# A change to a kernel

A Trainium2 kernel in raw Bass. Each change is traced through the code before it is run; then its result is given, and at the end why.

## The inputs

The reference program's inputs, by name, type and shape:

~~~text
L0_attn_x: float32 [16, 256, 128]
L0_attn_Wq: float32 [128, 128]
L0_attn_Wk: float32 [128, 128]
L0_attn_Wv: float32 [128, 128]
L0_attn_Wbeta: float32 [128, 4]
L0_attn_Wo: float32 [128, 128]
L0_attn_g_norm: float32 [32]
L0_ffn_W_r: float32 [128, 128]
L0_ffn_W_k: float32 [128, 128]
L0_ffn_W_v: float32 [128, 128]
L0_ffn_mu_r: float32 [128]
L0_ffn_mu_k: float32 [128]
L1_attn_Wq: float32 [8, 16, 128, 64]
L1_attn_bq: float32 [8, 16, 64]
L1_attn_Wk: float32 [8, 16, 128, 64]
L1_attn_bk: float32 [8, 16, 64]
L1_attn_Wv: float32 [8, 16, 128, 64]
L1_attn_bv: float32 [8, 16, 64]
L1_attn_Wo: float32 [8, 1024, 128]
L1_attn_bo: float32 [8, 128]
L1_attn_ln1_s: float32 [8, 128]
L1_attn_ln1_b: float32 [8, 128]
L1_attn_W1: float32 [8, 128, 512]
L1_attn_b1: float32 [8, 512]
L1_attn_W2: float32 [8, 512, 128]
L1_attn_b2: float32 [8, 128]
L1_attn_ln2_s: float32 [8, 128]
L1_attn_ln2_b: float32 [8, 128]
L1_ffn_weight: float32 [128, 128]
L1_ffn_ln_gamma: float32 [128]
L1_ffn_ln_beta: float32 [128]
L2_attn_Wq: float32 [128, 128]
L2_attn_bq: float32 [128]
L2_attn_Wk: float32 [128, 128]
L2_attn_bk: float32 [128]
L2_attn_Wv: float32 [128, 128]
L2_attn_bv: float32 [128]
L2_ffn_wi_w: float32 [512, 128]
L2_ffn_wo_w: float32 [128, 512]
L2_ffn_lora_As: float32 [8, 16, 128]
L2_ffn_lora_Bs: float32 [8, 512, 16]
L2_ffn_top_k_indices: int32 [2]
L2_ffn_top_k_values: float32 [2]
L3_attn_Wq: float32 [128, 128]
L3_attn_bq: float32 [128]
L3_attn_Wk: float32 [128, 128]
L3_attn_bk: float32 [128]
L3_attn_Wv: float32 [128, 128]
L3_attn_bv: float32 [128]
L3_attn_Wpos: float32 [128, 128]
L3_attn_Wout: float32 [128, 128]
L3_attn_bout: float32 [128]
L3_attn_u_bias: float32 [16, 8]
L3_attn_v_bias: float32 [16, 8]
L3_attn_ln_gamma: float32 [128]
L3_attn_ln_beta: float32 [128]
L3_ffn_w_gate: float32 [352, 128]
L3_ffn_w_up: float32 [352, 128]
L3_ffn_w_down: float32 [128, 352]
~~~

## The kernel

This version passes the check below. Parts that the changes do not touch are left out, as marked.

~~~python
import math
from contextlib import ExitStack
import concourse.bass as bass
import numpy as np
from concourse import mybir
F32 = mybir.dt.float32
I32 = mybir.dt.int32
BF16 = mybir.dt.bfloat16
ALU = mybir.AluOpType
ACT = mybir.ActivationFunctionType
AX = mybir.AxisListType
P = 128
B, T, D = 16, 256, 128
QT = 4
GT = QT * P
G = B * T // GT
# ... lines 17 to 61 left out
    def __init__(self, sem, per=1, credit=0, base=0):
        self.sem, self.per, self.credit, self.base = sem, per, credit, base
    def wait(self, eng, t, k=None):
        eng.wait_ge(self.sem, t * self.per + ((self.per if k is None else k) + self.credit + self.base))
    def wait_free(self, eng, t, k=None):
        eng.wait_ge(self.sem, t * self.per + ((self.per if k is None else k) + self.base))
# ... lines 68 to 73 left out
        self.sem, self.ev, self.at = ev.sem, ev, at
    def wait(self, eng, t, b=None):
        self.ev.wait(eng, t, self.at[(b or len(self.at)) - 1])
def over_groups(eng, parts, gate=None, opening=None):
    most = max(lag for lag, _ in parts)
    first = most + most % 2
    def slot(s):
        if s == most and gate:
            gate()
# ... lines 83 to 89 left out
    if most == first and gate:
        gate()
# ... lines 92 to 119 left out
def macaron(nc, A, out, stages=STAGES):
    ctx = ExitStack()
    with ctx:
# ... lines 123 to 128 left out
        def ev(name, per=1, credit=0, by=None, after=None):
            old = evs.get(after)
            if old:
                e = Ev(old.sem, per, credit, old.ended(G * stages.count(after_stage[after[:2]])) - credit)
            else:
                e = Ev(sem(name), per, credit)
                if credit:
                    grants.append((by, e))
            evs[name] = e
            return e
# ... lines 139 to 141 left out
            def scratch(name, shape):
                size = math.prod(shape[1:])
                at = taken.get(stage, 0)
                taken[stage] = at + size
                assert taken[stage] <= ARENA, (stage, name, taken[stage])
                a = arena[0:shape[0], at:at + size]
                if len(shape) > 2:
                    dims = "abcd"[:len(shape) - 1]
                    a = a.rearrange(f"p ({' '.join(dims)}) -> p {' '.join(dims)}", **dict(zip(dims, shape[1:])))
                return a
# ... lines 152 to 161 left out
        xn = sb("xn", [P, 2, QT, D])
# ... lines 163 to 183 left out
        def second_ln(n, eps, rep, apply_scale=None):
            def stats_dve(g, u):
                ln_applied.wait(nc.vector, g + n * G)
                for q in range(QT):
                    last = nc.vector.bn_stats(stats2[:, u, q, :], xn[:, u, q, :])
# ... lines 189 to 194 left out
            def rstd_pool(g, u):
                ln2_stats.wait(nc.gpsimd, g + rep * G)
                apart(nc.gpsimd)
                nc.gpsimd.tensor_scalar(rstd2[:, u, :], meanvar2[:, u, :, 1], eps, 1.0, ALU.add, ALU.mult)\
# ... lines 199 to 202 left out
            def apply_dve(g, u):
                ln2_rstd.wait(nc.vector, g + rep * G)
                xt_psum.wait_free(nc.vector, g + n * G)
                for q in range(QT):
                    last = nc.vector.tensor_scalar(zn[:, u, q, :], xn[:, u, q, :], meanvar2[:, u, q, 0:1],
                                                   rstd2[:, u, q:q + 1], ALU.subtract, ALU.mult)
# ... lines 209 to 215 left out
            return stats_dve, rstd_pool, apply_dve, transpose_pe
        def ln_steps(n, eps, src=None):
            def t(g):
                return g + n * G
            def stats_dve(g, u):
# ... lines 221 to 230 left out
            def rstd_pool(g, u):
                ln_stats.wait(nc.gpsimd, t(g))
                apart(nc.gpsimd)
                nc.gpsimd.tensor_scalar(rstd[:, u, :], meanvar[:, u, :, 1], eps, 1.0, ALU.add, ALU.mult)\
# ... lines 235 to 238 left out
            def apply_dve(g, u):
                ln_rstd.wait(nc.vector, t(g))
                xt_psum.wait_free(nc.vector, t(g))
                for q in range(QT):
                    last = nc.vector.tensor_scalar(xn[:, u, q, :], tile(g, q), meanvar[:, u, q, 0:1],
                                                   rstd[:, u, q:q + 1], ALU.subtract, ALU.mult)
                last.then_inc(ln_applied.sem, 1)
            def transpose_pe(g, u):
                ln_applied.wait(nc.tensor, t(g))
                xt_ready.wait_free(nc.tensor, t(g))
                for q in range(QT):
                    last = nc.tensor.transpose(bank[:, u, q * P:(q + 1) * P], xn[:, u, q, :], ident)
                last.then_inc(xt_psum.sem, 1)
            def copy_act(g, u):
                xt_psum.wait(nc.scalar, t(g))
                nc.scalar.activation(xT[:, u, :, 1:1 + T],
                                     bank[:, u, :].rearrange("p (s t) -> p s t", s=NQ), ACT.Copy)\
                    .then_inc(xt_ready.sem, 1)
            return stats_dve, rstd_pool, apply_dve, transpose_pe, copy_act
# ... lines 258 to 261 left out
        def gate(eng, n):
            if n:
                return lambda: x_written.wait(eng, n * G - 1)
            return None
# ... lines 266 to 296 left out
        def ffn0(n, rep):
            stats_dve, rstd_pool, apply_dve, transpose_pe, copy_act = ln_steps(n, 1e-5)
            def rk_pe(g, u):
# ... lines 300 to 302 left out
                for q in range(QT):
                    prev = xT[:, u, q // TQ, (q % TQ) * P:(q % TQ + 1) * P]
                    dst = bank[:, 2 + u, q * D:(q + 1) * D]
                    nc.tensor.matmul(dst, xT_tile(u, q), wr_now[:], start=True, stop=False)
                    nc.tensor.matmul(dst, prev, wr_prev[:], start=False, stop=True)
                dst = bank[:, 4 + u, :].rearrange("p (s t) -> p s t", s=NQ)
                nc.tensor.matmul(dst, wk_now[:], xT[:, u, :, 1:1 + T], start=True, stop=False)
                nc.tensor.matmul(dst, wk_prev[:], xT[:, u, :, 0:T], start=False, stop=True)\
# ... lines 311 to 328 left out
            def add_dve(g, u):
# ... lines 330 to 336 left out
                nc.vector.scalar_tensor_tensor(tiles(g), rv, 0.5, tiles(g), ALU.mult, ALU.add)\
                    .then_inc(x_written.sem, 1)
            programs["vector"].append(lambda e: over_groups(e, [(0, stats_dve), (1, apply_dve), (4, add_dve)]))
            programs["gpsimd"].append(lambda e: over_groups(e, [(0, rstd_pool)]))
            programs["tensor"].append(lambda e: over_groups(e, [(0, transpose_pe), (1, rk_pe), (2, v_pe)], gate(e, n)))
            programs["scalar"].append(lambda e: over_groups(e, [(0, copy_act), (1, act)], gate(e, n)))
# ... lines 343 to 350 left out
        if "ffn1" in used:
# ... lines 352 to 373 left out
            def ffn1_weights_dve(dve):
                nc.vector.tensor_reduce(w1s[:, 0:1], w1[:], AX.X, ALU.add, apply_absolute_value=True)\
                    .then_inc(f1_wsum, 1)
                dve.wait_ge(f1_wall, 1)
                steps = [
                    lambda: nc.vector.tensor_scalar(w1s[:, 1:2], w1s[:, 1:2], 1.0 / (P * P), None, ALU.mult),
                    lambda: nc.vector.tensor_scalar(w1s[:, 2:3], w1s[:, 1:2], 1e-5, None, ALU.add),
                    lambda: nc.vector.reciprocal(w1s[:, 3:4], w1s[:, 2:3]),
                    lambda: nc.vector.tensor_scalar(w1q[:], w1[:], w1s[:, 3:4], MAGIC, ALU.mult, ALU.add),
                    lambda: nc.vector.tensor_scalar(w1q[:], w1q[:], MAGIC, 1.0, ALU.subtract, ALU.min),
                    lambda: nc.vector.tensor_scalar(w1q[:], w1q[:], -1.0, None, ALU.max),
                ]
                for i, step in enumerate(steps):
                    step().then_inc(f1_wq, 1)
                    dve.wait_ge(f1_wq, i + 1)
            def ffn1_weights_pool(pool):
                pool.wait_ge(f1_wsum, 1)
                nc.gpsimd.partition_all_reduce(w1s[:, 1:2], w1s[:, 0:1], P, bass.bass_isa.ReduceOp.add)\
# ... lines 392 to 395 left out
        def ffn1(n, rep):
            stats_dve, rstd_pool, apply_dve, _, _ = ln_steps(n, 1e-5)
            stats2_dve, rstd2_pool, apply2_dve, transpose_pe = second_ln(n, 1e-3, ln2_reps[0])
            ln2_reps[0] += 1
            def affine_act(g, u):
                xt_psum.wait(nc.scalar, g + n * G)
                apart(nc.scalar)
                nc.scalar.activation(f1_all[:, bass.ds(g * GT, GT)], bank[:, u, :], ACT.Identity,
                                     bias=gb1[:, 1:2], scale=gb1[:, 0:1]).then_inc(xt_ready.sem, 1)
# ... lines 405 to 408 left out
            def scale_dve(dve):
# ... lines 410 to 412 left out
                steps = [
# ... lines 414 to 418 left out
                for i, step in enumerate(steps):
                    step().then_inc(f1_scale, 1)
# ... lines 421 to 441 left out
            def add_dve(g, u):
                f1_psum.wait(nc.vector, g + rep * G)
                nc.vector.scalar_tensor_tensor(tiles(g), bank[:, 2 + u, :].rearrange("p (q d) -> p q d", q=QT),
                                               f1_s[:, 4:5], tiles(g), ALU.mult, ALU.add)\
                    .then_inc(x_written.sem, 1)
            programs["vector"] += [
                lambda e: over_groups(e, [(0, stats_dve), (1, apply_dve), (1, stats2_dve), (2, apply2_dve),
                                          (3, max_dve)]),
                scale_dve,
                lambda e: over_groups(e, [(0, quant_dve), (2, add_dve)])]
            programs["gpsimd"] += [lambda e: over_groups(e, [(0, rstd_pool), (1, rstd2_pool)]), scale_pool]
            programs["tensor"] += [lambda e: over_groups(e, [(0, transpose_pe)]),
                                   lambda e: over_groups(e, [(0, product_pe)], gate(e, n))]
            programs["scalar"].append(lambda e: over_groups(e, [(0, affine_act)], gate(e, n)))
        FF2, FB2, EXPERTS, RANK = 512, 4, 8, 16
        if "ffn2" in used:
# ... lines 458 to 489 left out
            def ffn2_weights_dve(dve):
# ... lines 491 to 499 left out
                for k in range(2):
                    last = nc.vector.tensor_tensor(wk2[:, k, :], wiT[:], bank[:, 2 + k, :], ALU.add)
# ... lines 502 to 510 left out
        def ffn2(n, rep):
            stats_dve, rstd_pool, apply_dve, transpose_pe, copy_act = ln_steps(n, 1e-5)
# ... lines 513 to 528 left out
            def relu_dve(g, u):
                s = g + rep * G
                f2_psum.wait_free(nc.vector, s)
                for f in range(FB2):
# ... lines 533 to 537 left out
                    nc.vector.scalar_tensor_tensor(f2_h[:, u, f, :], f2_a[:, f % 2, :], topv[:, 0:1],
                                                   f2_b[:, f % 2, :], ALU.mult, ALU.add).then_inc(f2_sum.sem, 1)
# ... lines 540 to 549 left out
            def add_dve(g, u):
                f2_psum.wait(nc.vector, g + rep * G)
                nc.vector.scalar_tensor_tensor(tiles(g), bank[:, 6 + u, :].rearrange("p (q d) -> p q d", q=QT),
                                               0.5, tiles(g), ALU.mult, ALU.add).then_inc(x_written.sem, 1)
            programs["vector"].append(lambda e: over_groups(
                e, [(0, stats_dve), (1, apply_dve), (3, relu_dve), (4, add_dve)]))
            programs["gpsimd"].append(lambda e: over_groups(e, [(0, rstd_pool)]))
            programs["tensor"].append(lambda e: over_groups(
                e, [(0, transpose_pe), (1, up_pe), (2, down_pe)], gate(e, n)))
            programs["scalar"].append(lambda e: over_groups(e, [(0, copy_act), (1, relu_act)], gate(e, n)))
        FF3 = 352
        BLOCK = 16
        F3B = [(b * P, min(P, FF3 - b * P)) for b in range(-(-FF3 // P))]
        def fp4_steps(src, dst, scale, inv, v, m, nb):
            blocks = lambda a: a.rearrange("p (n k) -> p n k", k=BLOCK)
            spread = lambda a: a.unsqueeze(2).to_broadcast([a.shape[0], nb, BLOCK])
            return [
                lambda: nc.vector.tensor_reduce(scale, blocks(src), AX.X, ALU.max, apply_absolute_value=True),
                lambda: nc.vector.tensor_scalar(scale, scale, 1.0 / 6.0, 1e-12, ALU.mult, ALU.max),
                lambda: nc.vector.reciprocal(inv, scale),
                lambda: nc.vector.tensor_scalar(inv, inv, 1.0 - 2.0 ** -23, None, ALU.mult),
                lambda: nc.vector.tensor_tensor(blocks(v), blocks(src), spread(inv), ALU.mult),
                lambda: nc.vector.tensor_scalar(m.bitcast(I32), v.bitcast(I32), 0x7F800000, None, ALU.bitwise_and),
                lambda: nc.vector.tensor_scalar(m, m, 1.0, 1.5 * 2.0 ** 22, ALU.max, ALU.mult),
                lambda: nc.vector.tensor_tensor(v, v, m, ALU.add),
                lambda: nc.vector.tensor_tensor(v, v, m, ALU.subtract),
# ... lines 576 to 581 stand in the diff
            wg = sb("wg", [P, len(F3B), D])
            wu = sb("wu", [P, len(F3B), D])
            for i, (r0, rows) in enumerate(F3B):
                loads.append((wg[0:rows, i, :], A["L3_ffn_w_gate"][r0:r0 + rows, :]))
                loads.append((wu[0:rows, i, :], A["L3_ffn_w_up"][r0:r0 + rows, :]))
            wd = load("wd", [P, FF3], A["L3_ffn_w_down"])
            wgT, wuT = sb("wgT", [P, FF3]), sb("wuT", [P, FF3])
            wdT = sb("wdT", [P, len(F3B), D])
            for i, (r0, rows) in enumerate(F3B):
                turns += [(wg[0:rows, i, :], [(wgT[:, r0:r0 + rows], None)]),
                          (wu[0:rows, i, :], [(wuT[:, r0:r0 + rows], None)]),
                          (wd[:, r0:r0 + rows], [(wdT[0:rows, i, :], None)])]
            f3_scale = scratch("f3_scale", [P, NBH])
            f3_inv = scratch("f3_inv", [P, NBH])
# ... lines 596 to 609 stand in the diff
            f3_turned = ev("f3_turned", per=len(F3B), credit=2 * len(F3B), by="tensor")
            f3_copied = ev("f3_copied", per=len(F3B), credit=2, by="scalar")
            f3_psum = ev("f3_psum", credit=2, by="tensor")
            def ffn3_weights_dve(dve):
                k = 0
                jobs = [(w[0:rows, i, :], rows, D) for w in (wg, wu) for i, (_, rows) in enumerate(F3B)]
                for w, rows, cols in jobs + [(wd[:], P, FF3)]:
                    nb = cols // BLOCK
                    for step in fp4_steps(w, w, f3_scale[0:rows, 0:nb], f3_inv[0:rows, 0:nb],
                                          f3_v[0:rows, 0:cols], f3_m[0:rows, 0:cols], nb):
                        step().then_inc(f3_wstep, 1)
                        k += 1
                        dve.wait_ge(f3_wstep, k)
            prepare_first.append(ffn3_weights_dve)
        def ffn3(n, rep):
            stats_dve, rstd_pool, apply_dve, _, copy_act = ln_steps(n, 1e-5)
# ... lines 626 to 638 stand in the diff
                for q in range(QT):
                    last = nc.tensor.transpose(bank[:, u, q * P:(q + 1) * P], f3_xq[:, u, q, :], ident)
                last.then_inc(xt_psum.sem, 1)
            def up_pe(g, u):
                s = g + rep * G
                xt_ready.wait(nc.tensor, g + n * G)
                if n and isinstance(g, int) and g == 0:
                    x_written.wait(nc.tensor, n * G - 1)
                for q in range(QT):
                    f3_act.wait_free(nc.tensor, s, q + 1)
# ... lines 649 to 651 left out
            def silu_act(g, u):
                s = g + rep * G
                if n and isinstance(g, int) and g == 0:
                    x_written.wait(nc.scalar, n * G - 1)
                f3_mul.wait_free(nc.scalar, s)
                for q in range(QT):
                    f3_up.wait(nc.scalar, s, q + 1)
                    nc.scalar.activation(f3_silu[:, u, q, :], bank[:, 2 + 2 * (q % 2), 0:FF3], ACT.Silu)
                    nc.scalar.activation(f3_upc[:, u, q, :], bank[:, 3 + 2 * (q % 2), 0:FF3], ACT.Copy)\
                        .then_inc(f3_act.sem, 1)
            def quant_h_dve(g, u):
                s = g + rep * G
                f3_act.wait(nc.vector, s)
# ... lines 665 to 677 stand in the diff
                f3_hstep.wait(nc.tensor, s)
                for i, (r0, rows) in enumerate(F3B):
                    f3_copied.wait_free(nc.tensor, s, i + 1)
                    if i == 0:
                        x_written.wait(nc.tensor, t - 1)
                    for q in range(QT):
                        last = nc.tensor.transpose(bank[0:rows, 6 + i % 2, q * P:(q + 1) * P],
                                                   f3_hq[:, u, q, r0:r0 + rows], ident)
                    last.then_inc(f3_turned.sem, 1)
                f3_copied.wait(nc.tensor, s)
                for q in range(QT):
                    for i, (r0, rows) in enumerate(F3B):
# ... lines 690 to 692 left out
                last.then_inc(f3_psum.sem, 1)
            def copy_h_act(g, u):
                s = g + rep * G
                f3_psum.wait_free(nc.scalar, s)
                for i, (r0, rows) in enumerate(F3B):
                    f3_turned.wait(nc.scalar, s, i + 1)
                    nc.scalar.activation(f3_hT[0:rows, u, i, :], bank[0:rows, 6 + i % 2, :], ACT.Copy)\
                        .then_inc(f3_copied.sem, 1)
            def add_dve(g, u):
                f3_psum.wait(nc.vector, g + rep * G)
# ... lines 703 to 714 stand in the diff
            wk2a = load("wk2a", [P, P], A["L2_attn_Wk"])
            wv2 = load("wv2", [P, P], A["L2_attn_Wv"])
            rows2 = sb("rows2", [1, 3, P])
            for i, b in enumerate("qkv"):
                loads.append((rows2[:, i, :], A[f"L2_attn_b{b}"].rearrange("(a d) -> a d", a=1)))
            a2_w = sb("a2_w", [P, 2, P])
            a2_wr = sb("a2_wr", [P, 2, P])
            a2_wv = sb("a2_wv", [P, P])
            a2_rowr = sb("a2_rowr", [1, 2, P])
            a2_b = sb("a2_b", [P, 2])
# ... lines 725 to 747 left out
            def attn2_weights_dve(dve):
                for src, dst in ((a2_w, a2_wr), (rows2, a2_rowr)):
                    pairs = lambda a: a[:, 0:2, :].rearrange("p w (f two) -> p w f two", two=2)
                    a, b = pairs(src), pairs(dst)
                    nc.vector.tensor_tensor(b[:, :, :, 0], a[:, :, :, 0], a[:, :, :, 1], ALU.subtract)
                    last = nc.vector.tensor_tensor(b[:, :, :, 1], a[:, :, :, 1], a[:, :, :, 0], ALU.add)
# ... lines 754 to 766 left out
        def attn2(n, rep):
            stats_dve, rstd_pool, apply_dve, transpose_pe, copy_act = ln_steps(n, 1e-5)
            SC = 0.125
            def proj_pe(g, u):
# ... lines 771 to 777 left out
                for q in range(QT):
                    dst = bank[:, 4, q * D:(q + 1) * D]
                    nc.tensor.matmul(dst, xT_tile(u, q), a2_wv[:], start=True, stop=False)
                    last = nc.tensor.matmul(dst, ones[0:1, :], rows2[:, 2, :], start=False, stop=True)
                last.then_inc(a2_proj.sem, 1)
            def rope_dve(g, u):
                s = g + rep * G
                for i in range(2):
                    a2_proj.wait(nc.vector, s, i + 1)
                    nc.vector.scalar_tensor_tensor(
                        a2_qk[:, u, i, :].rearrange("p (s t) -> p s t", s=NQ),
                        bank[:, 2 + i, :].rearrange("p (s t) -> p s t", s=NQ), a2_b[:, i:i + 1],
                        table[:, C_ROPE:C_ROPE + T].unsqueeze(1).to_broadcast([P, NQ, T]),
                        ALU.add, ALU.mult).then_inc(a2_qkr.sem, 1)
            def v_act(g, u):
                s = g + rep * G
                a2_proj.wait(nc.scalar, s)
                nc.scalar.activation(a2_v[:, u, :, :].rearrange("p q d -> p (q d)"), bank[:, 4, :], ACT.Copy)\
# ... lines 796 to 823 left out
            def softmax_dve(g, u):
# ... lines 825 to 840 left out
                for q in range(QT):
                    b, i = q // TQ, q % TQ
                    last = nc.vector.scalar_tensor_tensor(tile(g, q), bank[:, 5 + b, i * D:(i + 1) * D],
                                                          a2_inv[:, q:q + 1], tile(g, q), ALU.mult, ALU.add)
                last.then_inc(x_written.sem, 1)
            def exp_act(g, u):
                s = g + rep * G
                for b in range(NQ):
                    a2_negd.wait(nc.scalar, s, b + 1)
                    for i in range(TQ):
                        q = b * TQ + i
                        last = nc.scalar.activation(a2_p[:, q, :], bank[:, 5 + b, i * T:(i + 1) * T], ACT.Exp,
                                                    bias=a2_neg[:, q:q + 1], scale=SC,
                                                    accum_out=a2_sum[:, q:q + 1])
                    last.then_inc(a2_pr.sem, 1)
            programs["vector"].append(lambda e: over_groups(
                e, [(0, stats_dve), (1, apply_dve), (3, rope_dve), (4, softmax_dve)]))
            programs["gpsimd"].append(lambda e: over_groups(e, [(0, rstd_pool)]))
            programs["tensor"].append(lambda e: over_groups(
                e, [(0, transpose_pe), (1, proj_pe), (2, attend_pe)], gate(e, n)))
            programs["scalar"].append(lambda e: over_groups(
                e, [(0, copy_act), (1, v_act), (2, exp_act)], gate(e, n)))
        H0, DK0 = 4, 32
        if "attn0" in used:
            scratch = stage_memory("attn0")
            w0 = sb("w0", [P, 3 * D + H0])
            for i, k in enumerate(("Wq", "Wk", "Wv")):
# ... lines 868 to 948 left out
        def attn0(n, rep):
            stats_dve, rstd_pool, apply_dve, transpose_pe, copy_act = ln_steps(n, 1e-5)
# ... lines 951 to 973 left out
            def keep_act(g):
# ... lines 975 to 978 left out
                for q in range(QT):
                    b = bank[:, 3 - q % 2, :]
                    a0_proj.wait(nc.scalar, g, q + 1)
                    nc.scalar.activation(a0_raw[:, q, :], b[:, 0:3 * D], ACT.Copy)
# ... lines 983 to 985 left out
            def squares_dve(g):
                a0_kept.wait(nc.vector, g)
                nc.vector.tensor_reduce(a0_rn[:], a0_sq.rearrange("p q (h k) -> p (q h) k", k=DK0),
                                        AX.X, ALU.add).then_inc(a0_ss.sem, 1)
# ... lines 990 to 992 left out
            def values_pool(g):
# ... lines 994 to 998 left out
                for q in range(QT):
                    last = nc.gpsimd.tensor_tensor(heads(a0_vb[:, g % 2, q, :]), heads(a0_raw[:, q, 2 * D:3 * D]),
                                                   a0_beta[:, q, :].unsqueeze(2).to_broadcast([P, H0, DK0]), ALU.mult)
                last.then_inc(a0_vbd.sem, 1)
            def unit_dve(g):
# ... lines 1004 to 1006 left out
                for q in range(QT):
                    rn = a0_rn[:, q * 2 * H0:(q + 1) * 2 * H0].unsqueeze(2).to_broadcast([P, 2 * H0, DK0])
# ... lines 1009 to 1011 left out
                for q in range(QT):
                    last = nc.vector.tensor_tensor(heads(a0_kb[:, q, :]), heads(a0_qk[:, q, D:2 * D]),
                                                   a0_beta[:, q, :].unsqueeze(2).to_broadcast([P, H0, DK0]), ALU.mult)
                last.then_inc(a0_ready.sem, 1)
            def turn_pe(g):
                a0_ready.wait(nc.tensor, g)
                for i, src in enumerate((a0_qk[:, :, 0:D], a0_qk[:, :, D:2 * D], a0_kb[:, :, :])):
# ... lines 1019 to 1023 left out
            def turn_act(g):
                if g >= 3:
                    a0_p["o"].wait(nc.scalar, g - 3)
                for i in range(3):
                    a0_turned.wait(nc.scalar, g, i + 1)
                    nc.scalar.activation(a0_T[:, g % 3, i, :], bank[:, 2 + i % 2, :], ACT.Copy)\
                        .then_inc(a0_tcopied.sem, 1)
            def heads_act(i, done):
                def fn(g):
# ... lines 1033 to 1038 left out
                    for h in range(H0):
                        last = nc.scalar.activation(a0_Z[blk(h), h, :], a0_T[blk(h), g % 3, i, :], ACT.Copy)
# ... lines 1041 to 1064 left out
            def agram_act(g):
                for j in range(QT):
# ... lines 1067 to 1069 left out
                    nc.scalar.activation(a0_A[:, g % 2, j, :, :], four(bank[:, 3 - j % 2, :]), ACT.Copy)\
                        .then_inc(a0_acopied.sem, 1)
            def mask_dve(g):
                for j in range(QT):
# ... lines 1074 to 1076 left out
                    nc.vector.tensor_tensor(a0_QK[:, j, :, :], four(bank[:, 3 - j % 2, :]),
                                            table[:, C_UPPER_EQ:C_UPPER_EQ + P].unsqueeze(1).to_broadcast([P, H0, P]),
                                            ALU.mult).then_inc(a0_masked.sem, 1)
            def diag_dve(g):
# ... lines 1081 to 1083 left out
                for k in range(P // DK0):
                    m = table[blk(k), C_UPPER + k * DK0:C_UPPER + (k + 1) * DK0]
                    last = nc.vector.tensor_tensor(
                        a0_diag[blk(k), :, :],
                        a0_A[blk(k), g % 2, :, :, blk(k)].rearrange("p q h c -> p (q h) c"),
                        m.unsqueeze(1).to_broadcast([DK0, QT * H0, DK0]), ALU.mult)
                last.then_inc(a0_diagd.sem, 1)
            def substitute_dve(rows):
                def fn(g):
# ... lines 1093 to 1102 left out
                    for r in rows:
# ... lines 1104 to 1107 left out
                        nc.vector.tensor_tensor(
                            prod, a0_As[:, r * DK0 + r:(r + 1) * DK0].unsqueeze(1).to_broadcast([P, DK0 // 2, m]),
                            xs[:, :, r:DK0], ALU.mult).then_inc(a0_sub.sem, 1)
                        a0_sub.wait(nc.vector, g, k + 1)
                        nc.vector.tensor_reduce(xs[:, :, r], prod, AX.X, ALU.add, negate=True)\
# ... lines 1113 to 1144 left out
            def spread_act(g):
                nc.scalar.wait_ge(a0_xloaded, 16 * (g + 1))
                for k, at in ((0, 0), (2, 1)):
                    last = nc.scalar.activation(a0_I02[blk(k), :, blk(at)], a0_Ic[blk(k), :, :], ACT.Copy)
                last.then_inc(a0_spread.sem, 1)
                a0_icd.wait(nc.scalar, g)
                for k in range(P // DK0):
                    nc.scalar.activation(a0_It[blk(k), :, blk(k)], a0_Itc[blk(k), :, :], ACT.Copy)
                for k in range(2):
                    last = nc.scalar.activation(a0_I64[blk(k), :, blk(k)], a0_Ic[blk(k), :, :], ACT.Copy)
# ... lines 1155 to 1157 left out
            def ax5_pe(b):
                def fn(g):
# ... lines 1160 to 1163 left out
                    for m, i in enumerate(each(b)):
# ... lines 1165 to 1169 left out
            def x5_act(b):
                def fn(g):
                    a0_p["x5"].wait(nc.scalar, g, b + 1)
                    src = first_bank(b).rearrange("p (s c) -> p s c", c=64)
                    for j in range(2):
                        last = nc.scalar.activation(a0_X5[blk(2 * j + 1), of_seq(b), blk(j)],
                                                    src[blk(2 * j), :, blk(j)], ACT.Copy)
                    last.then_inc(a0_c["x5"].sem, 1)
                return fn
            def i21_pe(b):
                def fn(g):
# ... lines 1181 to 1184 left out
                    for m, i in enumerate(each(b)):
# ... lines 1186 to 1189 left out
            def i21_act(b):
                def fn(g):
                    a0_p["i21"].wait(nc.scalar, g, b + 1)
                    src = second_bank(b)[:, 0:TQ * H0 * DK0].rearrange("p (s c) -> p s c", c=DK0)
                    nc.scalar.activation(a0_I64[blk(1), of_seq(b), blk(0)], src[0:DK0, :, :], ACT.Copy, scale=-1.0)\
                        .then_inc(a0_c["i21"].sem, 1)
                return fn
            def it5_pe(b):
                def fn(g):
                    for m, i in enumerate(each(b)):
# ... lines 1200 to 1206 left out
            def it5_act(b):
                def fn(g):
                    a0_p["it5"].wait(nc.scalar, g, b + 1)
                    src = first_bank(b).rearrange("p (s c) -> p s c", c=64)
                    for j in range(2):
                        last = nc.scalar.activation(a0_It[blk(2 * j), of_seq(b), blk(2 * j + 1)],
                                                    src[blk(j), :, blk(j)], ACT.Copy, scale=-1.0)
                    last.then_inc(a0_c["it5"].sem, 1)
                return fn
            def x6_pe(b):
                def fn(g):
                    a0_c["i21"].wait(nc.tensor, g, b + 1)
                    for m, i in enumerate(each(b)):
# ... lines 1220 to 1224 left out
            def x6_act(b):
                def fn(g):
                    a0_p["x6"].wait(nc.scalar, g, b + 1)
                    src = second_bank(b).rearrange("p (s c) -> p s c", c=64)
                    nc.scalar.activation(a0_X6[64:P, of_seq(b), :], src[0:64, :, :], ACT.Copy)\
                        .then_inc(a0_c["x6"].sem, 1)
                return fn
            def it6_pe(b):
                def fn(g):
                    a0_c["it5"].wait(nc.tensor, g, b + 1)
                    a0_c["x6"].wait(nc.tensor, g, b + 1)
                    for m, i in enumerate(each(b)):
# ... lines 1237 to 1240 left out
            def it6_act(b):
                def fn(g):
                    a0_p["it6"].wait(nc.scalar, g, b + 1)
                    src = first_bank(b).rearrange("p (s c) -> p s c", c=64)
                    nc.scalar.activation(a0_It[0:64, of_seq(b), 64:P], src[0:64, :, :], ACT.Copy, scale=-1.0)\
                        .then_inc(a0_c["it6"].sem, 1)
                return fn
            def err_pe(b, c):
                def fn(g):
# ... lines 1250 to 1254 left out
                    dst = first_bank(b) if c else second_bank(b)
                    for h in range(H0):
                        rhs = a0_r[:, b, blk(h)] if c else a0_vb[:, g % 2, b * TQ, blk(h)]
                        last = nc.tensor.matmul(dst[:, blk(h)], a0_It[:, (b * TQ + c) * H0 + h, :], rhs,
# ... lines 1259 to 1261 left out
            def err_act(b, c):
                def fn(g):
# ... lines 1264 to 1267 left out
                    nc.scalar.activation(a0_err[:, b, c, :], src[:, 0:D], ACT.Copy)\
# ... lines 1269 to 1276 left out
            def state_act(b):
                def fn(g):
                    a0_p["S"].wait(nc.scalar, g, b + 1)
                    for h in range(H0):
                        last = nc.scalar.activation(a0_S[blk(h), b, blk(h)], first_bank(b)[blk(h), blk(h)], ACT.Copy)
# ... lines 1282 to 1292 left out
            def rest_act(b):
                def fn(g):
                    a0_p["r"].wait(nc.scalar, g, b + 1)
                    nc.scalar.activation(a0_r[:, b, :], second_bank(b)[:, 0:D], ACT.Copy, scale=-1.0)\
                        .then_inc(a0_c["r"].sem, 1)
                return fn
            def o_pe(b):
                def fn(g):
# ... lines 1301 to 1304 left out
                    dst = second_bank(b)
                    for h in range(H0):
                        nc.tensor.matmul(dst[:, blk(h)], a0_QK[:, q0, h, :], a0_err[:, b, 0, blk(h)],
                                         start=True, stop=True)
                    nc.tensor.matmul(dst[:, D:2 * D], a0_T[:, g % 3, 0, q1 * P:(q1 + 1) * P], a0_S[:, b, :],
                                     start=True, stop=False)
                    for h in range(H0):
                        last = nc.tensor.matmul(dst[:, D + h * DK0:D + (h + 1) * DK0], a0_QK[:, q1, h, :],
# ... lines 1313 to 1315 left out
            def o_act(b):
                def fn(g):
# ... lines 1318 to 1321 left out
                    nc.scalar.activation(a0_o[:, b * TQ:(b + 1) * TQ, :],
                                         second_bank(b)[:, 0:TQ * D].rearrange("p (q d) -> p q d", q=TQ), ACT.Copy)\
# ... lines 1324 to 1326 left out
            def square_out_dve(g):
# ... lines 1328 to 1332 left out
                nc.vector.tensor_reduce(a0_orn[:], by_head(a0_os[:]), AX.X, ALU.add).then_inc(a0_osq.sem, 1)
            def out_pool(g):
                a0_osq.wait(nc.gpsimd, g)
                apart(nc.gpsimd)
                nc.gpsimd.tensor_scalar(a0_orn[:], a0_orn[:], 1.0 / DK0, 1e-5, ALU.mult, ALU.add)\
# ... lines 1338 to 1341 left out
            def norm_out_dve(g):
                a0_ornd.wait(nc.vector, g)
                nc.vector.tensor_tensor(by_head(a0_o[:]), by_head(a0_o[:]),
                                        a0_orn[:].unsqueeze(2).to_broadcast([P, QT * H0, DK0]), ALU.mult)\
# ... lines 1346 to 1353 left out
            def out_act(g):
                a0_oturned.wait(nc.scalar, g)
                a0_p["o"].wait(nc.scalar, g)
                nc.scalar.activation(a0_oT[:], bank[:, g % 2, :], ACT.Copy).then_inc(a0_ocopied.sem, 1)
# ... lines 1358 to 1364 left out
            def add_dve(g):
                a0_out.wait(nc.vector, g)
                nc.vector.tensor_tensor(tiles(g), bank[:, 1 - g % 2, :].rearrange("p (q d) -> p q d", q=QT), tiles(g),
                                        ALU.add).then_inc(x_written.sem, 1)
# ... lines 1369 to 1374 left out
            def both(step):
                return [(3, step(b)) for b in range(NQ)]
# ... lines 1377 to 1385 left out
            def program_act(e):
                e.wait_ge(a0_zeroed, 1)
                over_slots(
# ... lines 1389 to 1392 left out
                    + [(0, with_parity(copy_act))] + both(lambda b: err_act(b, 1)) + both(o_act)
# ... lines 1394 to 1491 left out
        def attn1(n, rep):
            stats_dve, rstd_pool, apply_dve, transpose_pe, _ = ln_steps(n, 1e-5)
# ... lines 1494 to 1498 left out
            def first_act(g, u):
                xt_psum.wait(nc.scalar, g + n * G)
                apart(nc.scalar)
                nc.scalar.activation(zT_of(g), bank[:, 0, :], ACT.Copy).then_inc(xt_ready.sem, 1)
# ... lines 1503 to 1538 left out
            def steps(layer):
# ... lines 1540 to 1676 left out
                def back_act(i):
                    def fn(g, u):
                        t = turn(g)
                        lns[i]["back"].wait(nc.scalar, t)
                        if i == 0:
                            lns[1]["in"].wait_free(nc.scalar, t)
                            nc.scalar.activation(a1_x1[:, u, :], bank[:, 0, :], ACT.Identity, bias=bd1[:, 2:3],
                                                 scale=bd1[:, 1:2]).then_inc(a1_x1d.sem, 1)
                        else:
                            apart(nc.scalar)
                            nc.scalar.activation(zT_of(g), bank[:, 0, :], ACT.Identity, bias=bd1[:, 5:6],
                                                 scale=bd1[:, 4:5]).then_inc(a1_zt.sem, 1)
# ... lines 1689 to 1750 left out
                def norm_act(i):
                    def fn(g, u):
                        t, e = turn(g), lns[i]
                        e["rstd"].wait(nc.scalar, t)
                        for q in range(QT):
                            last = nc.scalar.activation(a1_xn[:, i, q, :], bank[:, 0, q * P:(q + 1) * P], ACT.Identity,
                                                        scale=a1_rs[:, i, q:q + 1], bias=a1_nm[:, i, q:q + 1])
# ... lines 1758 to 1867 left out
            def fin_dve(g, u):
                a1_f_turned.wait(nc.vector, g)
                nc.vector.tensor_tensor(tiles(g), bank[:, 2 + u, :].rearrange("p (q d) -> p q d", q=QT), tiles(g),
                                        ALU.add).then_inc(x_written.sem, 1)
# ... lines 1872 to 1877 left out
            def program_act(e):
# ... lines 1879 to 1894 left out
                def bias_y(layer):
# ... lines 1896 to 1898 left out
                    nc.scalar.activation(bd1[:, 0:1], cols_d[:, bass.ds(layer, 1)], ACT.Copy).then_inc(a1_bias_y, 1)
# ... lines 1900 to 1911 left out
                def bias_h2(layer):
# ... lines 1913 to 1915 left out
                    nc.scalar.activation(bd1[:, 3:6], per_d(3, 3, layer), ACT.Copy).then_inc(a1_bias_h2, 1)
# ... lines 1917 to 1948 left out
        if "attn3" in used:
# ... lines 1950 to 2028 left out
            def attn3_weights_dve(dve):
# ... lines 2030 to 2034 left out
                nc.vector.scalar_tensor_tensor(a3_shift[:], table[:, C_HEAD:C_HEAD + H3], bcol3[:, 2:3], a3_shift[:],
                                               ALU.mult, ALU.subtract).then_inc(a3_shifted, 1)
# ... lines 2037 to 2044 left out
            def split_weights(src, rest, split, made, pool):
# ... lines 2046 to 2048 left out
                nc.gpsimd.tensor_tensor(rest, src, split[:, 0, 0, :], ALU.subtract).then_inc(made, 1)
# ... lines 2050 to 2052 left out
                nc.gpsimd.tensor_tensor(split[:, 0, 2, :], rest, split[:, 0, 1, :], ALU.subtract).then_inc(made, 1)
# ... lines 2054 to 2084 left out
        def attn3(n, rep):
            stats_dve, rstd_pool, apply_dve, _, _ = ln_steps(n, 1e-5)
# ... lines 2087 to 2089 left out
            def affine_act(g, u):
                xt_psum.wait(nc.scalar, g + n * G)
                nc.scalar.activation(xT[:, u, :, 1:1 + T], bank[:, u, :].rearrange("p (s t) -> p s t", s=NQ),
                                     ACT.Identity, bias=gb3[:, 1:2], scale=gb3[:, 0:1]).then_inc(xt_ready.sem, 1)
            def home(u, b, tail=False):
                return bank[:, u if (b == 1) != tail else 1 - u, :]
            def proj_pe(b):
                def fn(g, u):
# ... lines 2098 to 2107 left out
                    for j in range(TQ):
                        dst = home(u, b)[:, j * D:(j + 1) * D]
# ... lines 2110 to 2123 left out
            def rest_dve(b, ks):
                def fn(g, u):
                    s = g + rep * G
                    a3_x1.wait(nc.vector, s, 2 * (b + 1))
                    for k in ks:
                        a3_x3.wait_free(nc.vector, s, 2 * b + k + 1)
                        nc.vector.scalar_tensor_tensor(a3_rest[:, k, :], cols(k), b3[:, k:k + 1], a3_split[:, k, 0, :],
                                                       ALU.add, ALU.subtract).then_inc(a3_r1.sem, 1)
# ... lines 2132 to 2212 left out
            def scores_pe(w):
                b, h = w // H3, w % H3
                def fn(g, u):
# ... lines 2216 to 2218 left out
                    for i in range(TQ):
                        dst = bank[:, 6 + w % 2, i * T:(i + 1) * T]
# ... lines 2221 to 2254 left out
            def copy_act(w):
# ... lines 2256 to 2344 left out
            def add_dve(b):
# ... lines 2346 to 2451 left out
        with nc.Block() as block:
            @block.sync
            def _(sp):
                sp.dma_start(table[:], A["table"]).then_inc(table_loaded, 16)
                with nc.allow_non_contiguous_dma(reason="columns of biases"):
                    for dst, src in loads:
                        sp.dma_start(dst, src).then_inc(consts_loaded, 16)
# ... lines 2459 to 2484 left out
            def _(dve):
# ... lines 2486 to 2489 left out
                if "ffn0" in used:
                    nc.vector.tensor_scalar(mu1[:], mu[:], -1.0, 1.0, ALU.mult, ALU.add).then_inc(mu1_done, 1)
# ... lines 2492 to 2543 left out
~~~

## The check

Each version is built for the chip and then run in the instruction-level simulator with its race detector on. The run must end, and the outputs must be finite and agree with the reference within bounds. A version can fail by a data race, a semaphore race, a deadlock, NaN or inf, wrong values, a read of memory that it has not written, or a refusal by the build. The simulator fills memory that was never written with NaN and refuses most reads of bytes that still belong to an earlier tile.

## Change 1, to the kernel above

~~~diff
--- before.py
+++ after.py
@@ -576,6 +576,17 @@
                 lambda: nc.vector.tensor_tensor(blocks(dst), blocks(v), spread(scale), ALU.mult),
             ]
         FP4_STEPS = 10
+        FP4_HEAD = 6
+        FP4_MAGIC = 1.5 * 2.0 ** 22
+        def fp4_tail(dst, scale, v, m, nb):
+            blocks = lambda a: a.rearrange("p (n k) -> p n k", k=BLOCK)
+            return [
+                lambda: nc.vector.scalar_tensor_tensor(v, m, FP4_MAGIC, v, ALU.max, ALU.add),
+                lambda: nc.vector.scalar_tensor_tensor(v, m, FP4_MAGIC, v, ALU.max, ALU.subtract),
+                lambda: nc.vector.scalar_tensor_tensor(blocks(dst), blocks(v), -1.0,
+                                                       scale.unsqueeze(2).to_broadcast([P, nb, BLOCK]),
+                                                       ALU.mult, ALU.mult),
+            ]
         if "ffn3" in used:
             scratch = stage_memory("ffn3")
             NBH = QT * FF3 // BLOCK
@@ -596,14 +607,21 @@
             f3_v = scratch("f3_v", [P, QT * FF3])
             f3_m = scratch("f3_m", [P, QT * FF3])
             f3_h = scratch("f3_h", [P, QT, FF3])
+            NBX = QT * D // BLOCK
+            f3_xs = scratch("f3_xs", [P, NBX])
+            f3_xi = scratch("f3_xi", [P, NBX])
+            f3_xv = scratch("f3_xv", [P, QT * D])
+            f3_xm = scratch("f3_xm", [P, QT * D])
             f3_silu = scratch("f3_silu", [P, 2, QT, FF3])
             f3_upc = scratch("f3_upc", [P, 2, QT, FF3])
             f3_xq = scratch("f3_xq", [P, 2, QT, D])
             f3_hq = scratch("f3_hq", [P, 2, QT, FF3])
             f3_hT = scratch("f3_hT", [P, 2, len(F3B), GT])
             f3_wstep = sem("f3_wstep")
-            f3_xstep = ev("f3_xstep", per=FP4_STEPS)
-            f3_hstep = ev("f3_hstep", per=FP4_STEPS)
+            f3_xstep = ev("f3_xstep", per=FP4_STEPS - 1)
+            f3_hstep = ev("f3_hstep", per=FP4_STEPS - 1)
+            f3_xmagic = ev("f3_xmagic")
+            f3_hmagic = ev("f3_hmagic")
             f3_up = ev("f3_up", per=QT)
             f3_act = ev("f3_act", per=QT, credit=2, by="scalar")
             f3_mul = ev("f3_mul", credit=2, by="vector")
@@ -626,13 +644,27 @@
             def quant_x_dve(g, u):
                 s = g + rep * G
                 ln_applied.wait(nc.vector, g + n * G)
-                nb = QT * D // BLOCK
-                steps = fp4_steps(xn[:, u, :, :].rearrange("p q d -> p (q d)"),
-                                  f3_xq[:, u, :, :].rearrange("p q d -> p (q d)"),
-                                  f3_scale[:, 0:nb], f3_inv[:, 0:nb], f3_v[:, 0:QT * D], f3_m[:, 0:QT * D], nb)
+                dst = f3_xq[:, u, :, :].rearrange("p q d -> p (q d)")
+                steps = fp4_steps(xn[:, u, :, :].rearrange("p q d -> p (q d)"), dst, f3_xs[:], f3_xi[:],
+                                  f3_xv[:], f3_xm[:], NBX)[:FP4_HEAD]
                 for i, step in enumerate(steps):
                     step().then_inc(f3_xstep.sem, 1)
                     f3_xstep.wait(nc.vector, s, i + 1)
+            def round_x_dve(g, u):
+                s = g + rep * G
+                dst = f3_xq[:, u, :, :].rearrange("p q d -> p (q d)")
+                f3_xmagic.wait(nc.vector, s)
+                for i, step in enumerate(fp4_tail(dst, f3_xs[:], f3_xv[:], f3_xm[:], NBX)):
+                    step().then_inc(f3_xstep.sem, 1)
+                    f3_xstep.wait(nc.vector, s, FP4_HEAD + i + 1)
+            def magic_x_act(g, u):
+                s = g + rep * G
+                f3_xstep.wait(nc.scalar, s, FP4_HEAD)
+                nc.scalar.activation(f3_xm[:], f3_xm[:], ACT.Copy, scale=FP4_MAGIC).then_inc(f3_xmagic.sem, 1)
+            def magic_h_act(g, u):
+                s = g + rep * G
+                f3_hstep.wait(nc.scalar, s, FP4_HEAD)
+                nc.scalar.activation(f3_m[:], f3_m[:], ACT.Copy, scale=FP4_MAGIC).then_inc(f3_hmagic.sem, 1)
             def transpose_pe(g, u):
                 f3_xstep.wait(nc.tensor, g + rep * G)
                 xt_ready.wait_free(nc.tensor, g + n * G)
@@ -665,13 +697,20 @@
                 nc.vector.tensor_tensor(f3_h[:], f3_silu[:, u, :, :], f3_upc[:, u, :, :], ALU.mult)\
                     .then_inc(f3_mul.sem, 1)
                 f3_mul.wait(nc.vector, s)
-                f3_turned.wait_free(nc.vector, s)
-                steps = fp4_steps(f3_h[:].rearrange("p q f -> p (q f)"),
-                                  f3_hq[:, u, :, :].rearrange("p q f -> p (q f)"),
-                                  f3_scale[:], f3_inv[:], f3_v[:], f3_m[:], NBH)
+                dst = f3_hq[:, u, :, :].rearrange("p q f -> p (q f)")
+                steps = fp4_steps(f3_h[:].rearrange("p q f -> p (q f)"), dst, f3_scale[:], f3_inv[:],
+                                  f3_v[:], f3_m[:], NBH)[:FP4_HEAD]
                 for i, step in enumerate(steps):
                     step().then_inc(f3_hstep.sem, 1)
                     f3_hstep.wait(nc.vector, s, i + 1)
+            def round_h_dve(g, u):
+                s = g + rep * G
+                dst = f3_hq[:, u, :, :].rearrange("p q f -> p (q f)")
+                f3_hmagic.wait(nc.vector, s)
+                f3_turned.wait_free(nc.vector, s)
+                for i, step in enumerate(fp4_tail(dst, f3_scale[:], f3_v[:], f3_m[:], NBH)):
+                    step().then_inc(f3_hstep.sem, 1)
+                    f3_hstep.wait(nc.vector, s, FP4_HEAD + i + 1)
             def down_pe(g, u):
                 s = g + rep * G
                 t = g + n * G
@@ -703,12 +742,13 @@
                 nc.vector.scalar_tensor_tensor(tiles(g), bank[:, 7, :].rearrange("p (q d) -> p q d", q=QT),
                                                0.5, tiles(g), ALU.mult, ALU.add).then_inc(x_written.sem, 1)
             programs["vector"].append(lambda e: over_groups(
-                e, [(0, stats_dve), (1, apply_dve), (1, quant_x_dve), (2, quant_h_dve), (3, add_dve)]))
+                e, [(0, stats_dve), (1, apply_dve), (2, quant_h_dve), (1, quant_x_dve), (2, round_h_dve),
+                    (1, round_x_dve), (3, add_dve)]))
             programs["gpsimd"].append(lambda e: over_groups(e, [(0, rstd_pool)]))
             programs["tensor"].append(lambda e: over_groups(
                 e, [(0, transpose_pe), (0, up_pe), (1, down_pe)], gate(e, n)))
             programs["scalar"].append(lambda e: over_groups(
-                e, [(0, copy_act), (0, silu_act), (1, copy_h_act)], gate(e, n)))
+                e, [(1, magic_h_act), (0, magic_x_act), (1, copy_h_act), (0, copy_act), (0, silu_act)], gate(e, n)))
         if "attn2" in used:
             scratch = stage_memory("attn2")
             wq2 = load("wq2", [P, P], A["L2_attn_Wq"])
~~~

### Trace

1. The diff, hunk by hunk.
   - Constants `FP4_HEAD = 6`, `FP4_MAGIC`, and `fp4_tail`: three `scalar_tensor_tensor` steps.
   - Scratch: `f3_xs`, `f3_xi` [P, 32]; `f3_xv`, `f3_xm` [P, 512].
   - `f3_xstep` and `f3_hstep` go from per 10 to per 9. New events are `f3_xmagic` and `f3_hmagic`.
   - `quant_x_dve` keeps six steps. `round_x_dve`, `magic_x_act` and `magic_h_act` are new.
   - `quant_h_dve` keeps six steps. `round_h_dve` takes `f3_turned.wait_free` and the tail.
   - The vector list is reordered. The scalar list becomes `(1, magic_h_act), (0, magic_x_act), (1, copy_h_act), (0, copy_act), (0, silu_act)`. The tensor list is unchanged.

2. Arithmetic. The old steps 6 to 9 are m = max(m, 1)·M, v + m, v − m, times scale, with M = 1.5·2^22. In the new form, after six steps m holds the exponent bits of v, a power of two or 0. ScalarE multiplies it by M, which is exact for a power of two. The first tail step gives v1 = max(m, M) + v. The second gives max(m, M) − v1, the negative of the old v. The third multiplies by −1.0 and by scale. For |v| = 5: m = 4M, v1 = 4M + 5, and the same rounding as before. For |v| = 0.3: m = 0.25M, max gives M, as before. The values agree.

3. Are `FP4_MAGIC` and the operands legal? The scalar operand is an fp32 immediate, all tensors are SBUF fp32, and `Copy` with an immediate scale is used elsewhere (`scale=-1.0`). The broadcast of `scale` is [P, nb, 16], with nb = 32 for x and NBH = 4·352/16 = 88 for h, matching `blocks(dst)`. Legal as printed.

4. Counts. Head 6 plus tail 3 is 9, equal to `FP4_STEPS - 1`. For s = 0 the head brings `f3_xstep` to 6. `magic_x_act` waits for 0·9 + 6, and `round_x_dve` waits for 7, 8, 9. `transpose_pe` waits for 9. For s = 1 the values are 15 and 16 to 18; for s = 3, 33 and 36. No vector increment can carry the count past 6 without `f3_xmagic` reaching s + 1, and each wait is on a single incrementing engine. The same holds for `f3_hstep`. The counts close. The weight preparation still calls all ten steps with its own `k`.

5. Can x and h now clash in scratch? The vector order interleaves quant_h, quant_x, round_h and round_x, so shared `f3_v` and `f3_m` would be overwritten. The x path now uses `f3_xv`, `f3_xm`, `f3_xs`, `f3_xi`. Each is written by the head before the magic and the tail read it. ScalarE's in-place write of `f3_m` follows `f3_hstep` at 6, and the next head's write of `f3_m` follows round_h, which waited for `f3_hmagic`. Ordered.

6. Does moving `f3_turned.wait_free` expose `f3_hq`? The head does not write dst; only the last tail step does, and round_h waits before it. Closed.

7. Arena space. The growth is 32 + 32 + 512 + 512 = 1088 fp32, 4352 bytes per partition. `ARENA` is among the omitted lines, so the total cannot be judged.

8. The orders of the queues. From the list order in `over_groups`, slot k runs each part with g = k − lag. The inner lines of `slot` are left out. A reversal is excluded, because `(0, transpose_pe), (0, up_pe)` must run in that order: up waits on `xt_ready`, which depends on that transpose. The sequence of the new vector list, with lags 2, 1, 2, 1, also only has meaning in list order.
   - Tensor slot 0: transpose(0), up(0). Slot 1: transpose(1), up(1), down(0).
   - Scalar slot 0: magic_x(0), copy_act(0), silu(0). Slot 1: magic_h(0), magic_x(1), copy_h(0), copy_act(1), silu(1).
   - Vector slot 1: stats(1), apply(0), quant_x(0), round_x(0). Slot 2: stats(2), apply(1), quant_h(0), quant_x(1), round_h(0), round_x(1).

9. Run group 0. Vector reaches `f3_xstep` = 6, scalar does magic_x(0), and vector finishes at 9. Tensor transposes, scalar's copy_act(0) raises `xt_ready`, up(0) and silu(0) alternate to `f3_act` +4. Nothing blocks.

10. Run slot 1 up to the magics. Vector slot 2: quant_h(0) needs `f3_act` of group 0, which is there. Its head reaches `f3_hstep` = 6, and scalar's magic_h(0) runs. quant_x(1) brings `f3_xstep` to 15 and magic_x(1) runs. round_h(0) reaches 9 and round_x(1) reaches 18. The magics therefore match the vector order.

11. Does scalar's next item, copy_h(0), get its input? `f3_turned.wait(nc.scalar, s, i + 1)` at s = 0, i = 0 needs the credit of 6 plus 1. The only running increment is `last.then_inc(f3_turned.sem, 1)` in down_pe(0). On the tensor queue down(0) stands after up(1).

12. Can up(1) finish first? It begins with `xt_ready.wait(nc.tensor, g + n * G)` for g = 1. That count comes from copy_act(1), `.then_inc(xt_ready.sem, 1)` on scalar. In the new scalar list copy_act(1) stands after copy_h(0). So tensor holds at up(1) for copy_act(1), while scalar holds at copy_h(0) for down(0), which is behind up(1). Before the change the scalar order was copy_act(1), silu(1), copy_h(0), the same as the tensor's up(1), down(0), and no such cycle existed.

13. Could credits let it through? The credit on `f3_turned` is already added inside `wait`, so only real transposes meet it. `xt_ready.wait` likewise adds its credit. Even past that wait, up(1) at q = 2 needs `f3_act` at 4 + 3 = 7 while the credit 2 plus four from silu(0) gives 6; silu(1) is also behind copy_h(0). There are two independent edges of the same cycle. The Trainium skill's hang guide names an unsatisfiable set of semaphore waits as a usual kernel-level cause, and its TensorE page keeps matmuls in program order, so down(0) cannot overtake up(1).

14. Weighing. Arithmetic, counts, new buffers and their ordering hold. The arena total is unproven. The cycle in steps 11 to 13 arises on every schedule at the second slot of the first ffn3 stage, before any output of it can be wrong. The forecast is a deadlock; what could overturn it is an unseen part order inside `slot`.

Verdict before the run: it deadlocks (chance of passing: 5 in 100).

### Result

The version deadlocked.

~~~text
DeadlockException: Deadlock detected!
simulate(): machine quiescent with 16 timeline(s) still parked — deadlock:
  core 0 I-16563: parked on SemWait { wait: SyncWait { sync_type: semaphore, id: 144, ant_name: Some("f3_act"), wait_mode: sem_ge_imm, wait_value: Some(10), wait_reg: None }, receive_overhead_ns: 7 }
  core 0 I-22996: parked on SemWait { wait: SyncWait { sync_type: semaphore, id: 146, ant_name: Some("f3_turned"), wait_mode: sem_ge_imm, wait_value: Some(7), wait_reg: None }, receive_overhead_ns: 8 }
[cut]
~~~

## Trying a fix

Step 12 found this cycle. `f3_turned` at 7 is scalar's `copy_h_act` for group 0 (credit 6 plus 1). `f3_act` at 10 fits vector's `quant_h_dve` for group 1 (4 + 4 + 2). The repair returns `copy_h_act` behind `silu_act`, matching the tensor list.

~~~diff
--- before.py
+++ after.py
@@ -749,5 +749,5 @@
                 e, [(0, transpose_pe), (0, up_pe), (1, down_pe)], gate(e, n)))
             programs["scalar"].append(lambda e: over_groups(
-                e, [(1, magic_h_act), (0, magic_x_act), (1, copy_h_act), (0, copy_act), (0, silu_act)], gate(e, n)))
+                e, [(1, magic_h_act), (0, magic_x_act), (0, copy_act), (0, silu_act), (1, copy_h_act)], gate(e, n)))
         if "attn2" in used:
             scratch = stage_memory("attn2")
~~~

Scalar now serves `copy_act` and `silu_act` of group 1 before `copy_h_act` of group 0, so up and then down can run. The magics still match the vector order. `round_h_dve` for group 2 needs `f3_turned` at 9, supplied by the earlier down of group 0. Counts and buffers stay unchanged, and the build already accepted the arena. A race or numeric fault hidden by the deadlock remains the main risk. Chance of passing: 88 in 100.

The patched version passed the check.

The pass confirms that the order of scalar's list was the fault, in the simulator; the patched version was not run on a chip. The patch cures it and adds no wait. It gives up only the early place of `copy_h_act`; both magics, the split steps and the new buffers stay. Moving `(1, down_pe)` ahead of `(0, up_pe)` in the tensor list is another place to mend, which no run tested.

## Why change 1 failed

The deciding rule comes from the code: each queue runs its parts in list order, so two queues that feed each other must take their shared work in compatible orders. Before the change scalar's `(0, copy_act), (0, silu_act), (1, copy_h_act)` matched tensor's `(0, up_pe), (1, down_pe)`. The Trainium skill's PSUM page calls the ScalarE queue strict FIFO, and matmuls complete in program order, so a chip would hang too.

The trace in hindsight. Steps 11 and 12 decided it, and they hold. Step 13's second edge recounts correctly as well. Step 8 rested on the omitted body of `slot`; the parked values agree with the list order it inferred. The two printed lines show scalar's wait and vector's; tensor's wait at `up_pe` for group 1 is not among them and follows from the code. Step 7 left the arena open; the failing version was built and reached simulation, so its new scratch fits. The ordering and arithmetic of steps 2 to 6 were not shown by the failing run. The patched version keeps that code, and its pass supports them in the simulator.

To carry over. When parts are reordered in one engine's list of a software pipeline, walk the slots on every engine, at least up to the first in which all the parts run. Check that no wait stands in its queue before an increment that the awaited work itself needs, directly or through other queues, unless credits or earlier increments already cover that need.
